# A change to a kernel

A Trainium2 kernel in raw Bass for eight cores. Each change is traced through the code before it is run; then its result is given, and at the end why.

## The inputs

From the reference program:

~~~python
kernel_name = 'mk_prb_d1_jaxref_1024_84a341'
def setup_inputs(seed: int = 0):
    np.random.seed(seed)
    _w = jnp.asarray
    def _L0_attn_setup():
        import jax, jax.numpy as jnp
        import numpy as np
        SCALE = 1024 ** (-0.5)
        key = jax.random.key(seed)
        ks = jax.random.split(key, 5)
        b, s, d = (4, 4096, 1024)
        x = jax.random.normal(ks[0], (b, s, d), dtype=jnp.float32)
        w_std = (2.0 / (d + d)) ** 0.5
        Wq = jax.random.normal(ks[1], (d, d), dtype=jnp.float32) * w_std
        Wk = jax.random.normal(ks[2], (d, d), dtype=jnp.float32) * w_std
        Wv = jax.random.normal(ks[3], (d, d), dtype=jnp.float32) * w_std
        Wr = jax.random.normal(ks[4], (d, d), dtype=jnp.float32) * w_std
        return {'x': x, 'Wq': Wq, 'Wk': Wk, 'Wv': Wv, 'Wr': Wr}
    _L0_attn_in = _L0_attn_setup()
    def _L0_ffn_setup():
        import jax, jax.numpy as jnp
        import numpy as np
        HIDDEN = 1024
        INNER = 4096
        def _weight_quant(w):
            scale = 1.0 / jnp.clip(jnp.mean(jnp.abs(w)), 1e-05)
            wq = jnp.clip(jnp.round(w * scale), -1.0, 1.0) / scale
            return w + jax.lax.stop_gradient(wq - w)
        def _act_quant(x):
            scale = 127.0 / jnp.clip(jnp.max(jnp.abs(x), axis=-1, keepdims=True), 1e-05)
            xq = jnp.clip(jnp.round(x * scale), -128.0, 127.0) / scale
            return x + jax.lax.stop_gradient(xq - x)
        def _bitlinear(x, w):
            return jnp.einsum('bsi,oi->bso', _act_quant(x), _weight_quant(w))
        key = jax.random.key(seed)
        k0, k1, k2, k3 = jax.random.split(key, 4)
        x = jax.random.normal(k0, (4, 2048, HIDDEN), dtype=jnp.float32)
        w_gate = jax.random.normal(k1, (INNER, HIDDEN), dtype=jnp.float32) / np.sqrt(HIDDEN)
        w_up = jax.random.normal(k2, (INNER, HIDDEN), dtype=jnp.float32) / np.sqrt(HIDDEN)
        w_down = jax.random.normal(k3, (HIDDEN, INNER), dtype=jnp.float32) / np.sqrt(INNER)
        return {'x': x, 'w_gate': w_gate, 'w_up': w_up, 'w_down': w_down}
    _L0_ffn_in = _L0_ffn_setup()
    _d = {
        "L0_attn_x": _L0_attn_in["x"],
        "L0_attn_Wq": _L0_attn_in["Wq"],
        "L0_attn_Wk": _L0_attn_in["Wk"],
        "L0_attn_Wv": _L0_attn_in["Wv"],
        "L0_attn_Wr": _L0_attn_in["Wr"],
        "L0_ffn_w_gate": _L0_ffn_in["w_gate"],
        "L0_ffn_w_up": _L0_ffn_in["w_up"],
        "L0_ffn_w_down": _L0_ffn_in["w_down"],
    }
    _x0 = _d["L0_attn_x"]
    _d["L0_attn_x"] = jax.random.normal(jax.random.fold_in(jax.random.key(seed), 1), (16, 2048, 1024), dtype=_x0.dtype)
    del _x0
    return _d
~~~

## The kernel

This version passes the check below. Parts that the changes do not touch are left out, as marked.

~~~python
import numpy as np
import concourse.bass as bass
import concourse.mybir as mybir
from concourse.bass_utils import run_bass_kernel_spmd
from contextlib import ExitStack
F32 = mybir.dt.float32
BF16 = mybir.dt.bfloat16
FP8 = mybir.dt.float8e4
AF = mybir.ActivationFunctionType
ALU = mybir.AluOpType
AX = mybir.AxisListType
B = 2
S = 2048
D = 1024
I = 4096
TP = 128
NTB = S // TP
NT = B * NTB
SCALE = float(D) ** -0.5
EPS = 1e-5
# ... lines 21 to 27 stand in the diff
bn mv ln rstd xn16 tn xnT xnT_st
q q_max q_exp q_rec q_w2 q_sum gq
k p_max p_exp p_rec p_w2 k_sum gk_row gk_mm gk_col
cv_wq cv_wk cv_wv cv_wr wabs ws_red ws_mm ws_mean ws_inv
t_round t_low tern
wp0 wp1 wc0 wc1 wc_st0 wc_st1 wc_ld
xq_ld0 xq_ld1 xc xm xinv xs cgu xr xi tx xiT
gu g h hm hx hinv hs hr hq hq_st
hq_ld0 hq_ld1 th hqT xt_ld0 xt_ld1 xr_ld0 xr_ld1 c z cd d y y_st0 y_st1""".split()
def build_nc():
    nc = bass.Bass("TRN2", target_bir_lowering=False, dynamic_dma_scratch_size=2048)
    x_h = nc.dram_tensor("x", [NT * TP, D], F32, kind="ExternalInput").ap()
    wq_h = nc.dram_tensor("wq", [D, D], F32, kind="ExternalInput").ap()
    wk_h = nc.dram_tensor("wk", [D, D], F32, kind="ExternalInput").ap()
    wvT_h = nc.dram_tensor("wvT", [D, D], F32, kind="ExternalInput").ap()
    wr_h = nc.dram_tensor("wr", [D, D], F32, kind="ExternalInput").ap()
    wgT_h = nc.dram_tensor("wgT", [D, I], F32, kind="ExternalInput").ap()
    wuT_h = nc.dram_tensor("wuT", [D, I], F32, kind="ExternalInput").ap()
    wdT_h = nc.dram_tensor("wdT", [I, D], F32, kind="ExternalInput").ap()
    y_h = nc.dram_tensor("y", [NT * TP, D], F32, kind="ExternalOutput").ap()
    xnT_h = nc.dram_tensor("xnT_s", [NT * TP, D], BF16, kind="Internal").ap()
    hq_h = nc.dram_tensor("hq_s", [NT * TP, I], BF16, kind="Internal").ap()
    wc1_h = nc.dram_tensor("wc1_s", [128, 8 * D], BF16, kind="Internal").ap()
    def sb(name, shape, dtype, off_kb):
        return nc.alloc_sbuf_tensor_at(name, shape, dtype, offset=int(off_kb * KB)).ap()
# ... lines 53 to 62 left out
    wmean = sb("wmean", [128, 4], F32, 4.21875)
    winv = sb("winv", [128, 4], F32, 4.25)
    gkcol = sb("gkcol", [128, 16], F32, 4.28125)
    bnst = cut(sb("bnst", [128, 24], F32, 4.34375), 2, 12)
    hm4 = sb("hm4", [128, 4], F32, 4.4375)
    mv = sb("mv", [128, 2 * NT], F32, 4.46875)
    cgu = sb("cgu", [128, 2 * NT], F32, 4.71875)
    def column(name, i):
        return sb(name, [128, NT], F32, 4.96875 + 0.125 * i)
    lnv, rstd, qneg, qsum, qrec = [column(n, i) for i, n in enumerate(
        ("lnv", "rstd", "qneg", "qsum", "qrec"))]
    pneg, psum_, prec, xmax, xinv, xsc = [column(n, 5 + i) for i, n in enumerate(
        ("pneg", "psum_", "prec", "xmax", "xinv", "xsc"))]
    hmax, hinv, hsc, cdv = [column(n, 11 + i) for i, n in enumerate(
        ("hmax", "hinv", "hsc", "cdv"))]
    wg8 = sb("wg8", [128, 8 * I], FP8, 8.25)
    wu8 = sb("wu8", [128, 8 * I], FP8, 40.25)
    wq_sb = sb("wq_sb", [128, 8 * D], BF16, 40.25)
# ... lines 81 to 87 stand in the diff
    h_sb = sb("h_sb", [128, I], F32, 120.25)
    wk_sb = [sb("wk0_sb", [128, 8 * D], BF16, 136.25), sb("wk1_sb", [128, 8 * D], BF16, 40.25)]
    wc_sb = sb("wc_sb", [128, 8 * D], BF16, 136.25)
    wring = cut(sb("wring", [128, NW * D], F32, 152.25), NW, D)
    xring = cut(sb("xring", [128, 4 * D], F32, 176.25), 4, D)
    tlow = cut(sb("tlow", [128, 2 * D], BF16, 192.25), 2, D)
    junk = sb("junk", [128, D], BF16, 196.25)
    gqbc = cut(sb("gqbc", [128, 2 * D], F32, 198.25), 2, D)
    e_sb = cut(sb("e_sb", [128, 2 * D], F32, 206.25), 2, D)
    w2 = cut(sb("w2", [128, 2 * D], BF16, 214.25), 2, D)
    xc = sb("xc", [128, D], F32, 198.25)
    g_sb = cut(sb("g_sb", [128, 2 * 512], F32, 202.25), 2, 512)
    xi = sb("xi", [128, D], BF16, 206.25)
# ... lines 101 to 103 left out
    hqT_b = sb("hqT_b", [128, I], BF16, 8.25)
    P01 = nc.alloc_psum_tensor("P01", [128, D], F32).ap()
    P23 = nc.alloc_psum_tensor("P23", [128, D], F32).ap()
    P45 = nc.alloc_psum_tensor("P45", [128, D], F32).ap()
# ... lines 108 to 110 left out
    pair = [P01, P23]
# ... lines 112 to 114 left out
    def half(ap, i):
        return ap[:, i * 512:(i + 1) * 512]
    def blk(ap, k):
        return ap[:, k * 128:(k + 1) * 128]
    def col(ap, t):
        return ap[:, t:t + 1]
    def on_slot(n, t):
        return 16 * (t // n + 1)
    def hqT_home(q):
        return hqT_b if q >= NT - LAG and (q - (NT - LAG)) % 2 == 0 else hqT_a
    def piece_order():
        out = [("wq", k) for k in range(8)]
        for t in range(NT):
            out.append(("absg", t))
            if 18 <= t < 26:
                out.append(("wk", t - 18))
        for t in range(NT):
            out.append(("absu", t))
            if 3 <= t < 11:
# ... lines 134 to 149 stand in the diff
    POS = {p: i for i, p in enumerate(PIECES)}
# ... lines 151 to 157 stand in the diff
            return wvT_h[k * 128:(k + 1) * 128, :]
        if kind == "wr":
            return wr_h[(k % 8) * 128:(k % 8 + 1) * 128, :]
# ... lines 161 to 171 stand in the diff
    def piece_at(p):
        i = POS[p]
        return wring[i % NW], "w_ld%d" % (i % NW), 16 * (i // NW + 1)
    with ExitStack() as stack:
        M = {n: stack.enter_context(nc.semaphore(n)) for n in EVENTS}
        block = stack.enter_context(nc.Block())
        def sync_prog(e):
            pos = [0]
            def pieces_through(p):
                while pos[0] <= POS[p]:
                    i = pos[0]
                    if i >= NW:
                        name, value = piece_freed(PIECES[i - NW])
                        e.wait_ge(M[name], value)
                    e.dma_start(out=wring[i % NW], in_=piece_src(PIECES[i])).then_inc(
                        M["w_ld%d" % (i % NW)], 16)
                    pos[0] += 1
# ... lines 189 to 195 left out
            def down_loads(q):
# ... lines 197 to 199 left out
                else:
                    e.wait_ge(M["k_sum"], NT)
                    e.wait_ge(M["wc_st%d" % s], 4 * 16)
                    e.wait_ge(M["xnT_st"], 16 * NT)
                e.dma_start(out=xt[s], in_=xnT_h[rows(q), :]).then_inc(M["xt_ld%d" % s], 16)
                if q >= 2:
                    e.wait_ge(M["y_st%d" % s], on_slot(2, q - 2))
                e.dma_start(out=xring[2 + s], in_=x_h[rows(q), :]).then_inc(M["xr_ld%d" % s], 16)
                e.wait_ge(M["hq_st"], 16 * (q + 1))
                for r in range(4):
                    if 4 * q + r >= 2:
                        e.wait_ge(M["th"], 4 * q + r - 1)
                    e.dma_start(out=hqr[r % 2], in_=hq_h[rows(q), r * D:(r + 1) * D]).then_inc(
                        M["hq_ld%d" % (r % 2)], 16)
# ... lines 214 to 230 stand in the diff
            e.wait_ge(M["y_st1"], 16 * NTB)
        def gpsimd_prog(e):
            e.iota(iotat[:], [[1, 128]], channel_multiplier=-1,
                   allow_small_or_imprecise_dtypes=True).then_inc(M["iota"], 1)
        def vector_prog(e):
            e.memset(ones_b[:], 1.0).then_inc(M["consts"], 1)
            e.memset(ones_f[:], 1.0).then_inc(M["consts"], 1)
            e.memset(epsv[:], EPS).then_inc(M["consts"], 1)
            e.memset(magv[:], MAGIC).then_inc(M["consts"], 1)
            e.wait_ge(M["iota"], 1)
            e.tensor_single_scalar(ident[:], iotat[:], 0.0, ALU.is_equal).then_inc(M["consts"], 1)
            def moments(t):
                xb = xring[t % 4]
                e.wait_ge(M["x_ld%d" % (t % 4)], on_slot(4, t))
                for i in range(2):
                    e.bn_stats(bnst[t % 2][:, 6 * i:6 * i + 6], half(xb, i)).then_inc(M["bn"], 1)
                e.wait_ge(M["bn"], 2 * t + 2)
                e.bn_aggr(mv[:, 2 * t:2 * t + 2], bnst[t % 2]).then_inc(M["mv"], 1)
            def normalise(t):
                e.wait_ge(M["rstd"], t + 1)
                if t >= 2:
                    e.wait_ge(M["tn"], t - 1)
                e.tensor_scalar(xn16[t % 2], xring[t % 4], col(mv, 2 * t), col(rstd, t),
                                ALU.subtract, ALU.mult).then_inc(M["xn16"], 1)
            def to_bf16(p, home, event, scale):
                slot, sem, value = piece_at(p)
                e.wait_ge(M[sem], value)
                e.tensor_scalar_mul(home, slot, scale).then_inc(M[event], 1)
            def query_max(t):
                e.wait_ge(M["q"], t + 1)
                e.reduce_max(col(qneg, t), pair[t % 2][:], axis=AX.X,
                             negate=True).then_inc(M["q_max"], 1)
            def query_weighted(t):
                e.wait_ge(M["q_exp"], t + 1)
                e.reciprocal(col(qrec, t), col(qsum, t)).then_inc(M["q_rec"], 1)
# ... lines 266 to 268 left out
                e.scalar_tensor_tensor(w2[t % 2], pair[t % 2][:], col(qrec, t), e_sb[t % 2],
                                       ALU.mult, ALU.mult).then_inc(M["q_w2"], 1)
            def key_weight(n):
                b, k = divmod(n, 8)
                slot, sem, value = piece_at(("wk", n))
                e.wait_ge(M[sem], value)
                e.wait_ge(M["gq"], b + 1)
                e.tensor_tensor(wk_sb[b][:, k * D:(k + 1) * D], slot, gqbc[b],
                                ALU.mult).then_inc(M["cv_wk"], 1)
            def key_max(t):
                e.wait_ge(M["k"], t + 1)
                e.reduce_max(col(pneg, t), pair[t % 2][:], axis=AX.X,
                             negate=True).then_inc(M["p_max"], 1)
            def key_weighted(t):
                e.wait_ge(M["p_exp"], t + 1)
                e.reciprocal(col(prec, t), col(psum_, t)).then_inc(M["p_rec"], 1)
                e.wait_ge(M["p_rec"], t + 1)
                if t >= 2:
                    e.wait_ge(M["k_sum"], t - 1)
                else:
                    e.wait_ge(M["q_sum"], NT)
                e.scalar_tensor_tensor(w2[t % 2], pair[t % 2][:], col(prec, t), e_sb[t % 2],
                                       ALU.mult, ALU.mult).then_inc(M["p_w2"], 1)
            def weight_sum(i):
                e.wait_ge(M["wabs"], 32 * (i + 1))
                e.reduce_sum(col(wred, i), wsum[:, 32 * i:32 * i + 32],
                             axis=AX.X).then_inc(M["ws_red"], 1)
            def weight_mean(i):
                e.wait_ge(M["ws_mm"], i + 1)
                e.tensor_scalar(col(wmean, i), P7f[:, 0:1], 1.0 / (I * D), 1e-5, ALU.mult,
                                ALU.max).then_inc(M["ws_mean"], 1)
                e.wait_ge(M["ws_mean"], i + 1)
                e.reciprocal(col(winv, i), col(wmean, i)).then_inc(M["ws_inv"], 1)
            def ternary(kind, k):
                n = {"rndg": 0, "rndu": 32, "rndd": 64}[kind] + k
                slot, _, _ = piece_at((kind, k))
                e.wait_ge(M["t_round"], n + 1)
                if n >= 2:
                    e.wait_ge(M["tern"], n - 1)
                e.tensor_scalar(tlow[n % 2], slot, MAGIC, 1.0, ALU.subtract,
                                ALU.min).then_inc(M["t_low"], 1)
                if kind == "rndd":
# ... lines 311 to 317 stand in the diff
                                    saturate=False).then_inc(M["tern"], 1)
            def key_total(b):
                e.wait_ge(M["gk_mm"], b + 1)
                e.tensor_scalar_mul(gkcol[:, 8 * b:8 * b + 8], P6f[:, 0:8],
# ... lines 322 to 342 stand in the diff
            weight_sum(0)
            for t in range(NT):
# ... lines 345 to 373 stand in the diff
                                ALU.subtract, ALU.mult).then_inc(M["xc"], 1)
                e.wait_ge(M["xc"], t + 1)
                e.reduce_max(col(xmax, t), xc[:], axis=AX.X,
                             apply_absolute_value=True).then_inc(M["xm"], 1)
                e.wait_ge(M["xm"], t + 1)
                e.tensor_scalar(col(xinv, t), col(xmax, t), 1e-5, 1.0 / 127.0, ALU.max,
# ... lines 380 to 387 stand in the diff
                e.wait_ge(M["xr"], t + 1)
# ... lines 389 to 412 stand in the diff
                e.scalar_tensor_tensor(h_sb[:, jj * 512:(jj + 1) * 512], half(P23, jj % 2),
                                       col(cgu, 2 * t + 1), g_sb[n % 2], ALU.mult,
                                       ALU.mult).then_inc(M["h"], 1)
                if jj % 2 == 1:
                    r = jj // 2
                    e.wait_ge(M["h"], n + 1)
                    e.reduce_max(hm4[:, r:r + 1], h_sb[:, r * D:(r + 1) * D], axis=AX.X,
                                 apply_absolute_value=True).then_inc(M["hm"], 1)
            def quantise_h(t):
                e.wait_ge(M["hm"], 4 * t + 4)
                e.reduce_max(col(hmax, t), hm4[:], axis=AX.X).then_inc(M["hx"], 1)
                e.wait_ge(M["hx"], t + 1)
                e.tensor_scalar(col(hinv, t), col(hmax, t), 1e-5, 1.0 / 127.0, ALU.max,
                                ALU.mult).then_inc(M["hinv"], 1)
                e.wait_ge(M["hinv"], t + 1)
                e.reciprocal(col(hsc, t), col(hinv, t)).then_inc(M["hs"], 1)
# ... lines 429 to 431 left out
                for r in range(4):
                    hr = h_sb[:, r * D:(r + 1) * D]
                    e.tensor_scalar(hr, hr, col(hsc, t), MAGIC, ALU.mult,
                                    ALU.add).then_inc(M["hr"], 1)
                    e.wait_ge(M["hr"], 4 * t + r + 1)
                    e.tensor_scalar_sub(hq[:, r * D:(r + 1) * D], hr, MAGIC).then_inc(M["hq"], 1)
            def add_rows(q, i):
                if i == 0:
                    e.wait_ge(M["xr_ld%d" % (q % 2)], on_slot(2, q))
                    e.tensor_scalar_mul(col(cdv, q), col(hinv, q), wmean[:, 2:3]).then_inc(M["cd"], 1)
                e.wait_ge(M["c"], 2 * q + i + 1)
                xr = half(xring[2 + q % 2], i)
                e.tensor_tensor(xr, xr, half(P45, i), ALU.add).then_inc(M["z"], 1)
            def add_down(q):
                e.wait_ge(M["cd"], q + 1)
                for i in range(2):
                    e.wait_ge(M["d"], 2 * q + i + 1)
                    e.wait_ge(M["z"], 2 * q + i + 1)
# ... lines 450 to 474 stand in the diff
            for q in range(NT - LAG, NT):
                add_rows(q, 0)
                add_rows(q, 1)
                add_down(q)
        def scalar_prog(e):
            e.preload_act_table_set("natural_log_exp_and_others")
            def x_load(t):
                if t >= 4:
                    e.wait_ge(M["xn16"], t - 3)
                e.dma_start(out=xring[t % 4], in_=x_h[rows(t), :]).then_inc(
                    M["x_ld%d" % (t % 4)], 16)
            def inv_std(t):
                e.wait_ge(M["mv"], t + 1)
                e.activation(col(lnv, t), col(mv, 2 * t + 1), AF.Ln,
                             bias=epsv[:, 0:1]).then_inc(M["ln"], 1)
                e.wait_ge(M["ln"], t + 1)
                e.activation(col(rstd, t), col(lnv, t), AF.Exp, scale=-0.5).then_inc(M["rstd"], 1)
            def rows_out(t):
                e.wait_ge(M["tn"], t + 1)
                e.copy(xnT[t], tbank[t % 2][:]).then_inc(M["xnT"], 1)
            def rows_store(t):
                e.wait_ge(M["xnT"], t + 1)
                e.dma_start(out=xnT_h[rows(t), :], in_=xnT[t]).then_inc(M["xnT_st"], 16)
            def query_exp(t):
# ... lines 499 to 501 left out
                e.activation(e_sb[t % 2], pair[t % 2][:], AF.Exp, bias=col(qneg, t),
                             accum_out=col(qsum, t)).then_inc(M["q_exp"], 1)
            def key_exp(t):
                e.wait_ge(M["p_max"], t + 1)
                if t >= 2:
                    e.wait_ge(M["p_w2"], t - 1)
                e.activation(e_sb[t % 2], pair[t % 2][:], AF.Exp, bias=col(pneg, t),
                             accum_out=col(psum_, t)).then_inc(M["p_exp"], 1)
            def query_total(b):
                e.wait_ge(M["q_sum"], NTB * (b + 1))
                e.copy(gqbc[b], P45[:]).then_inc(M["gq"], 1)
            def key_row(b):
                e.wait_ge(M["k_sum"], NTB * (b + 1))
                e.copy(gqbc[b][0:1, :], P45[0:1, :]).then_inc(M["gk_row"], 1)
            def sum_abs(n):
                slot, sem, value = piece_at((("absg", "absu", "absd")[n // 32], n % 32))
                e.wait_ge(M[sem], value)
                if n:
                    e.wait_ge(M["wabs"], n)
                e.activation(junk[:], slot, AF.Abs, accum_out=col(wsum, n)).then_inc(M["wabs"], 1)
            def round_piece(n):
                i = n // 32
                slot, sem, value = piece_at((("rndg", "rndu", "rndd")[i], n % 32))
                e.wait_ge(M["ws_inv"], i + 1)
# ... lines 526 to 549 stand in the diff
                    query_total(1)
                if t == 17:
                    key_row(0)
                key_exp(t)
                sum_abs(32 + t)
# ... lines 555 to 568 stand in the diff
                    e.wait_ge(M["gu"], 8 * (t - 1))
                e.copy(xiT[t % 2], P7[:]).then_inc(M["xiT"], 1)
            def silu(t, jj):
                n = 8 * t + jj
                e.wait_ge(M["gu"], n + 1)
                if n >= 2:
                    e.wait_ge(M["h"], n - 1)
                e.activation(g_sb[n % 2], half(P01, jj % 2), AF.Silu,
                             scale=col(cgu, 2 * t)).then_inc(M["g"], 1)
            def hqT_out(q, r):
                e.wait_ge(M["th"], 4 * q + r + 1)
                if q:
                    e.wait_ge(M["d"], 2 * q if q < NT - LAG else 2 * (q - 1))
                e.copy(hqT_home(q)[:, r * D:(r + 1) * D], P6[:]).then_inc(M["hqT"], 1)
            def hq_store(t):
                e.wait_ge(M["hq"], 4 * t + 4)
                e.dma_start(out=hq_h[rows(t), :], in_=hq[:]).then_inc(M["hq_st"], 16)
            def y_store(q):
                e.wait_ge(M["y"], 2 * q + 2)
                e.dma_start(out=y_h[rows(q), :], in_=xring[2 + q % 2]).then_inc(
                    M["y_st%d" % (q % 2)], 16)
# ... lines 590 to 600 stand in the diff
                        hq_store(t - 1)
                    if jj == 2 and q >= 1:
# ... lines 603 to 617 stand in the diff
                    hqT_out(q, r)
                y_store(q - 1)
            y_store(NT - 1)
        def tensor_prog(e):
            e.wait_ge(M["consts"], NCONST)
            def turned(bank, of, event):
                for k in range(8):
                    inst = e.transpose(blk(bank, k), blk(of, k), ident[:])
                inst.then_inc(M[event], 1)
            def turn_rows(t):
                e.wait_ge(M["xn16"], t + 1)
                if t >= 2:
                    e.wait_ge(M["xnT"], t - 1)
# ... lines 631 to 636 stand in the diff
                                        start=(k == 0), stop=(k == 7))
                inst.then_inc(M[event], 1)
            def query(t):
                e.wait_ge(M["xnT"], t + 1)
                if t >= 2:
                    e.wait_ge(M["q_w2"], t - 1)
                project(t, wq_sb, "q")
            def key(t):
                e.wait_ge(M["p_w2"] if t >= 2 else M["q_w2"], t - 1 if t >= 2 else NT - 1 + t)
                if t % NTB == 0:
                    e.wait_ge(M["cv_wk"], 8 * (t // NTB + 1))
                project(t, wk_sb[t // NTB], "k")
            def total(t, event):
                for i in range(2):
                    inst = e.matmul(half(P45, i), ones_b[:], half(w2[t % 2], i),
                                    start=(t % NTB == 0), stop=(t % NTB == NTB - 1))
                inst.then_inc(M[event], 1)
# ... lines 654 to 658 left out
            def key_sum(t):
                e.wait_ge(M["p_w2"], t + 1)
                if t == 0:
                    e.wait_ge(M["gq"], 2)
                if t == NTB:
                    e.wait_ge(M["gk_row"], 1)
                total(t, "k_sum")
            def weight_total(i):
                e.wait_ge(M["ws_red"], i + 1)
                e.matmul(P7f[:, 0:1], ones_f[:], col(wred, i), start=True,
                         stop=True).then_inc(M["ws_mm"], 1)
            def key_column(b):
                e.wait_ge(M["gk_row"], b + 1)
                for k in range(8):
                    inst = e.matmul(P6f[:, k:k + 1], blk(gqbc[b], k)[0:1, :], ones_f[0:1, 0:1],
# ... lines 674 to 684 stand in the diff
                key(t)
                if t == 0:
                    query_sum(NT - 1)
                else:
                    key_sum(t - 1)
                if t == 1:
                    weight_total(0)
                if t == 18:
                    key_column(0)
# ... lines 694 to 725 stand in the diff
                for k in range(8):
                    c = k * I + jj * 512
                    e.matmul(half(P01, jj % 2), blk(xiT[t % 2], k), wg8[:, c:c + 512],
                             start=(k == 0), stop=(k == 7))
                    inst = e.matmul(half(P23, jj % 2), blk(xiT[t % 2], k), wu8[:, c:c + 512],
                                    start=(k == 0), stop=(k == 7))
                inst.then_inc(M["gu"], 1)
            def turn_hidden(q, r):
                e.wait_ge(M["hq_ld%d" % (r % 2)], 16 * (2 * q + r // 2 + 1))
                if 4 * q + r:
                    e.wait_ge(M["hqT"], 4 * q + r)
                turned(P6, hqr[r % 2], "th")
            def rows_times_joint(q, i):
# ... lines 739 to 744 left out
                for k in range(8):
                    c = k * D + i * 512
                    inst = e.matmul(half(P45, i), blk(xt[q % 2], k), wc_sb[:, c:c + 512],
                                    start=(k == 0), stop=(k == 7))
                inst.then_inc(M["c"], 1)
            def down(q, turn_next):
                e.wait_ge(M["hqT"], 4 * q + 4)
                home = hqT_home(q)
                for i in range(2):
                    e.wait_ge(M["z"], 2 * q + i + 1)
                    for k in range(32):
                        c = k * D + i * 512
                        inst = e.matmul(half(P45, i), blk(home, k), wd8[:, c:c + 512],
                                        start=(k == 0), stop=(k == 31))
                        if k == 31:
                            inst.then_inc(M["d"], 1)
# ... lines 761 to 773 stand in the diff
                    if jj == 4 and t + 1 < NT:
                        turn_xi(t + 1)
                    if q >= 0 and jj in (5, 6):
                        rows_times_joint(q, jj - 5)
                if q == 0:
                    e.wait_ge(M["tern"], 96)
                if q >= 0:
                    down(q, t == NT - 1)
            for q in range(NT - LAG, NT):
                rows_times_joint(q, 0)
                rows_times_joint(q, 1)
                down(q, q + 1 < NT)
# ... lines 786 to 792 left out
def kernel(L0_attn_x, L0_attn_Wq, L0_attn_Wk, L0_attn_Wv, L0_attn_Wr,
           L0_ffn_w_gate, L0_ffn_w_up, L0_ffn_w_down):
    x = np.ascontiguousarray(np.asarray(L0_attn_x, dtype=np.float32))
    wq = np.ascontiguousarray(np.asarray(L0_attn_Wq, dtype=np.float32))
    wk = np.ascontiguousarray(np.asarray(L0_attn_Wk, dtype=np.float32))
    wvT = np.ascontiguousarray(np.asarray(L0_attn_Wv, dtype=np.float32).T)
    wr = np.ascontiguousarray(np.asarray(L0_attn_Wr, dtype=np.float32))
# ... lines 800 to 802 left out
    if not _NC_CACHE:
        _NC_CACHE.append(build_nc())
    nc = _NC_CACHE[0]
    in_maps = []
    for c in range(8):
        in_maps.append({
            "x": np.ascontiguousarray(x[2 * c:2 * c + 2].reshape(NT * TP, D)),
            "wq": wq, "wk": wk, "wvT": wvT, "wr": wr,
# ... lines 811 to 815 left out
~~~

## The check

Each version is built for the chip and then run in the instruction-level simulator with its race detector on. The run must end, and the outputs must be finite and agree with the reference within bounds. A version can fail by a data race, a semaphore race, a deadlock, NaN or inf, wrong values, a read of memory that it has not written, or a refusal by the build. The simulator fills memory that was never written with NaN and refuses most reads of bytes that still belong to an earlier tile.

## Change 1, to the kernel above

~~~diff
--- before.py
+++ after.py
@@ -21,7 +21,7 @@
 KB = 1024
 MAGIC = 1.5 * 2.0 ** 23
 NW = 6
-LAG = 5
+LAG = 9
 NCONST = 5
 EVENTS = """iota consts
 x_ld0 x_ld1 x_ld2 x_ld3 w_ld0 w_ld1 w_ld2 w_ld3 w_ld4 w_ld5
@@ -81,7 +81,7 @@
     xn16 = cut(sb("xn16", [128, 2 * D], BF16, 56.25), 2, D)
     xnT = cut(sb("xnT", [128, NT * D], BF16, 72.25), NT, D)
     wvT_sb = sb("wvT_sb", [128, 8 * D], BF16, 72.25)
-    wr_sb = [sb("wr0_sb", [128, 8 * D], BF16, 88.25), sb("wr1_sb", [128, 8 * D], BF16, 104.25)]
+    wr_sb = sb("wr_sb", [128, 8 * D], BF16, 88.25)
     wd8 = sb("wd8", [128, 32 * D], FP8, 72.25)
     hqT_a = sb("hqT_a", [128, I], BF16, 104.25)
     hq = sb("hq", [128, I], BF16, 112.25)
@@ -134,16 +134,15 @@
                 out.append(("wk", t + 5))
             if t >= 2:
                 out.append(("rndg", t - 2))
-            if 17 <= t < 25:
-                out.append(("wv", t - 17))
-            if 24 <= t:
-                out.append(("wr", t - 24))
-        out += [("rndg", 30), ("rndg", 31)] + [("rndu", k) for k in range(8)]
-        out += [("wr", 8 + k) for k in range(8)]
-        for m in range(8):
-            out.append(("wq2", m))
-            out += [("rndu", 8 + 3 * m + i) for i in range(3)]
-        out += [("absd", k) for k in range(32)]
+        out += [("rndg", 30), ("rndg", 31)] + [("rndu", k) for k in range(32)]
+        for jj in range(8):
+            out += [("wv", jj), ("wr", jj), ("absd", jj)]
+        for b in range(2):
+            for jj in range(8):
+                out += [("wq2", 8 * b + jj), ("absd", 8 + 16 * b + jj)]
+            if b == 0:
+                for jj in range(8):
+                    out += [("wr", 8 + jj), ("absd", 16 + jj)]
         out += [("rndd", k) for k in range(32)]
         return out
     PIECES = piece_order()
@@ -151,7 +150,7 @@
     def piece_src(p):
         kind, k = p
         if kind in ("wq", "wq2"):
-            return wq_h[k * 128:(k + 1) * 128, :]
+            return wq_h[(k % 8) * 128:(k % 8 + 1) * 128, :]
         if kind == "wk":
             return wk_h[(k % 8) * 128:(k % 8 + 1) * 128, :]
         if kind == "wv":
@@ -161,11 +160,11 @@
         if kind in ("absd", "rndd"):
             return wdT_h[k * 128:(k + 1) * 128, :]
         w = wgT_h if kind in ("absg", "rndg") else wuT_h
-        return w[(k // 4) * 128:(k // 4 + 1) * 128, (k % 4) * D:(k % 4 + 1) * D]
+        return w[(k % 8) * 128:(k % 8 + 1) * 128, (k // 8) * D:(k // 8 + 1) * D]
     def piece_freed(p):
         kind, k = p
         return {"wq": ("cv_wq", k + 1), "wk": ("cv_wk", k + 1), "wv": ("cv_wv", k + 1),
-                "wr": ("cv_wr", k + 1), "wq2": ("wc1", 2 * k + 2),
+                "wr": ("cv_wr", k + 1), "wq2": ("wc%d" % (k // 8), 2 * (k % 8) + 2),
                 "absg": ("wabs", k + 1), "absu": ("wabs", 32 + k + 1), "absd": ("wabs", 64 + k + 1),
                 "rndg": ("t_low", k + 1), "rndu": ("t_low", 32 + k + 1),
                 "rndd": ("t_low", 64 + k + 1)}[kind]
@@ -214,17 +213,17 @@
                 if q == NTB - 1:
                     e.wait_ge(M["c"], 2 * NTB)
                     e.dma_start(out=wc_sb[:], in_=wc1_h[:, :]).then_inc(M["wc_ld"], 16)
-            pieces_through(("wr", 15))
+            pieces_through(("absu", 8))
             x_again(0)
             x_again(1)
             pieces_through(("rndu", 31))
             for t in range(NT + LAG):
                 if t + 2 < NT:
                     x_again(t + 2)
-                if t < 2:
-                    pieces_through(("absd", 16 * t + 15))
-                elif t < 5:
-                    pieces_through(("rndd", min(31, 11 * (t - 2) + 10)))
+                if 1 <= t < 5:
+                    pieces_through(("absd", 8 * t - 1))
+                elif 5 <= t < 9:
+                    pieces_through(("rndd", 8 * (t - 5) + 7))
                 if t >= LAG:
                     down_loads(t - LAG)
             e.wait_ge(M["y_st0"], 16 * NTB)
@@ -311,7 +310,7 @@
                     home = wd8[:, k * D:(k + 1) * D]
                 else:
                     w8 = wg8 if kind == "rndg" else wu8
-                    c = (k // 4) * I + (k % 4) * D
+                    c = (k % 8) * I + (k // 8) * D
                     home = w8[:, c:c + D]
                 e.wait_ge(M["t_low"], n + 1)
                 e.tensor_scalar_max(home, tlow[n % 2], -1.0,
@@ -322,21 +321,25 @@
                                     1.0 / SCALE).then_inc(M["gk_col"], 1)
                 e.wait_ge(M["gk_col"], b + 1)
             def value_out(n):
-                b, k = divmod(n, 8)
-                to_bf16(("wr", n), wr_sb[b][:, k * D:(k + 1) * D], "cv_wr", col(gkcol, n))
+                k = n % 8
+                to_bf16(("wr", n), wr_sb[:, k * D:(k + 1) * D], "cv_wr", col(gkcol, n))
             moments(0)
             normalise(0)
             moments(1)
+            for k in range(4):
+                to_bf16(("wq", k), wq_sb[:, k * D:(k + 1) * D], "cv_wq", SCALE)
             normalise(1)
-            for k in range(8):
+            moments(2)
+            for k in range(4, 8):
                 to_bf16(("wq", k), wq_sb[:, k * D:(k + 1) * D], "cv_wq", SCALE)
-            moments(2)
+            normalise(2)
+            moments(3)
             for t in range(NT):
                 query_max(t)
                 if t + 3 < NT:
-                    moments(t + 3)
-                if t + 2 < NT:
-                    normalise(t + 2)
+                    normalise(t + 3)
+                if t + 4 < NT:
+                    moments(t + 4)
                 query_weighted(t)
                 if 18 <= t < 26:
                     key_weight(t - 18)
@@ -345,29 +348,13 @@
                 key_max(t)
                 if t == 1:
                     weight_mean(0)
+                if t >= 3:
+                    ternary("rndg", t - 3)
+                key_weighted(t)
                 if 3 <= t < 11:
                     key_weight(t + 5)
-                if t >= 3:
-                    ternary("rndg", t - 3)
                 if t == 19:
                     key_total(0)
-                if t == 17:
-                    e.wait_ge(M["xnT_st"], 16 * NT)
-                if 17 <= t < 25:
-                    k = t - 17
-                    to_bf16(("wv", k), wvT_sb[:, k * D:(k + 1) * D], "cv_wv", 1.0)
-                if 24 <= t:
-                    value_out(t - 24)
-                key_weighted(t)
-            weight_sum(1)
-            for k in (29, 30, 31):
-                ternary("rndg", k)
-            weight_mean(1)
-            for k in range(8):
-                ternary("rndu", k)
-            key_total(1)
-            for n in range(8, 16):
-                value_out(n)
             def quantise_x(t):
                 e.wait_ge(M["xq_ld%d" % (t % 2)], on_slot(2, t))
                 e.tensor_scalar(xc[:], xring[t % 2], col(mv, 2 * t), col(rstd, t),
@@ -380,8 +367,6 @@
                                 ALU.mult).then_inc(M["xinv"], 1)
                 e.wait_ge(M["xinv"], t + 1)
                 e.reciprocal(col(xsc, t), col(xinv, t)).then_inc(M["xs"], 1)
-                e.tensor_scalar_mul(cgu[:, 2 * t:2 * t + 2], wmean[:, 0:2],
-                                    col(xinv, t)).then_inc(M["cgu"], 1)
                 e.wait_ge(M["xs"], t + 1)
                 e.tensor_scalar(xc[:], xc[:], col(xsc, t), MAGIC, ALU.mult,
                                 ALU.add).then_inc(M["xr"], 1)
@@ -389,24 +374,28 @@
                 if t:
                     e.wait_ge(M["tx"], t)
                 e.tensor_scalar_sub(xi[:], xc[:], MAGIC).then_inc(M["xi"], 1)
-            for m in range(8):
-                slot, sem, value = piece_at(("wq2", m))
+            def row_scales(t):
+                e.tensor_scalar_mul(cgu[:, 2 * t:2 * t + 2], wmean[:, 0:2],
+                                    col(xinv, t)).then_inc(M["cgu"], 1)
+            def joint_out(b, m):
+                slot, sem, value = piece_at(("wq2", 8 * b + m))
                 e.wait_ge(M[sem], value)
-                e.wait_ge(M["wp0"], m + 1)
-                for i in range(2):
-                    c = m * D + i * 512
-                    e.tensor_tensor(wc_sb[:, c:c + 512], half(slot, i), half(P01, i),
-                                    ALU.add).then_inc(M["wc0"], 1)
-                e.wait_ge(M["wp1"], m + 1)
-                if m >= 2:
+                if b == 1 and m >= 2:
                     e.wait_ge(M["wc_st%d" % (m % 2)], on_slot(2, m - 2))
                 for i in range(2):
-                    e.tensor_tensor(half(w2[m % 2], i), half(slot, i), half(P23, i),
-                                    ALU.add).then_inc(M["wc1"], 1)
-                for i in range(3):
-                    ternary("rndu", 8 + 3 * m + i)
-                if m == 5:
-                    quantise_x(0)
+                    home = wc_sb[:, m * D:(m + 1) * D] if b == 0 else w2[m % 2]
+                    e.wait_ge(M["wp%d" % b], 2 * m + i + 1)
+                    e.tensor_tensor(half(home, i), half(slot, i), half(P45, i),
+                                    ALU.add).then_inc(M["wc%d" % b], 1)
+            weight_sum(1)
+            quantise_x(0)
+            weight_mean(1)
+            row_scales(0)
+            for k in (29, 30, 31):
+                ternary("rndg", k)
+            key_total(1)
+            for k in range(8):
+                ternary("rndu", k)
             def hidden(t, jj):
                 n = 8 * t + jj
                 e.wait_ge(M["g"], n + 1)
@@ -450,25 +439,29 @@
                     xr = half(xring[2 + q % 2], i)
                     e.scalar_tensor_tensor(xr, half(P45, i), col(cdv, q), xr, ALU.mult,
                                            ALU.add).then_inc(M["y"], 1)
-            rnd = [0]
             for t in range(NT):
                 q = t - LAG
-                if t == 2:
-                    weight_sum(2)
                 for jj in range(8):
+                    step = 8 * t + jj
                     hidden(t, jj)
-                    if jj == 1:
-                        if t == 2:
-                            weight_mean(2)
-                        if t + 1 < NT:
-                            quantise_x(t + 1)
+                    if jj == 1 and t + 1 < NT:
+                        quantise_x(t + 1)
+                        row_scales(t + 1)
+                    if t == 0 and jj < 6:
+                        for k in range(4):
+                            ternary("rndu", 8 + 4 * jj + k)
+                    if t in (1, 3):
+                        value_out(4 * (t - 1) + jj)
+                    if t in (2, 4):
+                        joint_out(t // 2 - 1, jj)
+                    if step == 39:
+                        weight_sum(2)
+                    if step == 40:
+                        weight_mean(2)
+                    if 42 <= step < 74:
+                        ternary("rndd", step - 42)
                     if q >= 0 and jj in (5, 6):
                         add_rows(q, jj - 5)
-                    if 2 <= t < 5 and jj >= 2:
-                        for _ in range(2):
-                            if rnd[0] < min(32, 11 * (t - 1)):
-                                ternary("rndd", rnd[0])
-                                rnd[0] += 1
                 quantise_h(t)
                 if q >= 0:
                     add_down(q)
@@ -526,24 +519,37 @@
                 e.wait_ge(M[sem], value)
                 e.activation(slot, slot, AF.Identity, scale=col(winv, i),
                              bias=magv[:, 0:1]).then_inc(M["t_round"], 1)
+            def value_in(k):
+                slot, sem, value = piece_at(("wv", k))
+                e.wait_ge(M[sem], value)
+                e.copy(wvT_sb[:, k * D:(k + 1) * D], slot).then_inc(M["cv_wv"], 1)
+            def joint_store(m):
+                e.wait_ge(M["wc1"], 2 * m + 2)
+                e.dma_start(out=wc1_h[:, m * D:(m + 1) * D], in_=w2[m % 2]).then_inc(
+                    M["wc_st%d" % (m % 2)], 16)
             for t in range(4):
                 x_load(t)
             e.wait_ge(M["consts"], NCONST)
-            for t in range(3):
-                inv_std(t)
-                if t < 2:
-                    rows_out(t)
+            inv_std(0)
+            inv_std(1)
+            rows_out(0)
+            x_load(4)
+            inv_std(2)
+            rows_out(1)
+            x_load(5)
+            inv_std(3)
+            x_load(6)
             for t in range(NT):
                 if t == 17:
                     query_total(0)
                 query_exp(t)
-                if t + 3 < NT:
-                    inv_std(t + 3)
                 if t + 2 < NT:
                     rows_out(t + 2)
+                if t + 7 < NT:
+                    x_load(t + 7)
+                if t + 4 < NT:
+                    inv_std(t + 4)
                 sum_abs(t)
-                if t + 4 < NT:
-                    x_load(t + 4)
                 rows_store(t)
             for t in range(NT):
                 if t == 1:
@@ -555,14 +561,8 @@
                 if t >= 2:
                     round_piece(t - 2)
             key_row(1)
-            for n in range(30, 40):
-                round_piece(n)
-            for m in range(8):
-                for i in range(3):
-                    round_piece(40 + 3 * m + i)
-                e.wait_ge(M["wc1"], 2 * m + 2)
-                e.dma_start(out=wc1_h[:, m * D:(m + 1) * D], in_=w2[m % 2]).then_inc(
-                    M["wc_st%d" % (m % 2)], 16)
+            round_piece(30)
+            round_piece(31)
             def xi_out(t):
                 e.wait_ge(M["tx"], t + 1)
                 if t >= 2:
@@ -590,11 +590,16 @@
             e.wait_ge(M["cgu"], 1)
             e.preload_act_table_set("silu_and_others")
             xi_out(0)
-            done = [0, 0]
+            for k in range(8):
+                round_piece(32 + k)
             for t in range(NT):
                 q = t - LAG
                 for jj in range(8):
+                    step = 8 * t + jj
                     silu(t, jj)
+                    if t == 0 and jj < 6:
+                        for k in range(4):
+                            round_piece(40 + 4 * jj + k)
                     if q >= 0 and jj < 4:
                         hqT_out(q, jj)
                     if jj == 1 and t:
@@ -603,15 +608,16 @@
                         y_store(q - 1)
                     if jj == 4 and t + 1 < NT:
                         xi_out(t + 1)
-                    if t < 2:
-                        for _ in range(2):
-                            sum_abs(64 + done[0])
-                            done[0] += 1
-                    if 2 <= t < 5 and jj >= 1:
-                        for _ in range(2):
-                            if done[1] < min(32, 11 * (t - 1)):
-                                round_piece(64 + done[1])
-                                done[1] += 1
+                    if t == 1:
+                        value_in(jj)
+                    if 1 <= t < 5:
+                        sum_abs(64 + 8 * (t - 1) + jj)
+                    if t == 4 and jj:
+                        joint_store(jj - 1)
+                    if step == 40:
+                        joint_store(7)
+                    if 41 <= step < 73:
+                        round_piece(64 + step - 41)
             hq_store(NT - 1)
             for q in range(NT - LAG, NT):
                 for r in range(4):
@@ -631,6 +637,8 @@
                 turned(tbank[t % 2], xn16[t % 2], "tn")
             def project(t, w, event):
                 for k in range(8):
+                    if event == "q" and t == 0:
+                        e.wait_ge(M["cv_wq"], k + 1)
                     for i in range(2):
                         c = k * D + i * 512
                         inst = e.matmul(half(pair[t % 2], i), blk(xnT[t], k), w[:, c:c + 512],
@@ -674,11 +682,11 @@
                                     start=True, stop=True)
                 inst.then_inc(M["gk_mm"], 1)
             turn_rows(0)
-            e.wait_ge(M["cv_wq"], 8)
+            turn_rows(1)
             for t in range(NT):
-                if t + 1 < NT:
-                    turn_rows(t + 1)
                 query(t)
+                if t + 2 < NT:
+                    turn_rows(t + 2)
                 if t:
                     query_sum(t - 1)
             for t in range(NT):
@@ -694,32 +702,35 @@
             key_sum(NT - 1)
             weight_total(1)
             key_column(1)
-            e.wait_ge(M["cv_wv"], 8)
-            for m in range(8):
-                for b in range(2):
+            def joint(b, m):
+                if m == 0:
+                    e.wait_ge(M["cv_wv"], 8)
                     e.wait_ge(M["cv_wr"], 8 * (b + 1))
+                    e.wait_ge(M["gk_row"], 2)
+                for i in range(2):
                     if m:
-                        e.wait_ge(M["wc%d" % b], 2 * m)
-                    else:
-                        e.wait_ge(M["p_w2"], NT - 1 + b)
-                    for i in range(2):
-                        for k in range(8):
-                            c = k * D + i * 512
-                            inst = e.matmul(half(pair[b], i),
-                                            wvT_sb[:, k * D + m * 128:k * D + (m + 1) * 128],
-                                            wr_sb[b][:, c:c + 512], start=(k == 0), stop=(k == 7))
+                        e.wait_ge(M["wc%d" % b], 2 * m - 1 + i)
+                    elif b:
+                        e.wait_ge(M["wc0"], 15 + i)
+                    for k in range(8):
+                        c = k * D + i * 512
+                        inst = e.matmul(half(P45, i),
+                                        wvT_sb[:, k * D + m * 128:k * D + (m + 1) * 128],
+                                        wr_sb[:, c:c + 512], start=(k == 0), stop=(k == 7))
                     inst.then_inc(M["wp%d" % b], 1)
             def turn_xi(t):
                 e.wait_ge(M["xi"], t + 1)
                 if t:
                     e.wait_ge(M["xiT"], t)
-                if t <= 3:
-                    e.wait_ge(M["ws_mean"], 3 if t == 3 else 2)
+                if t in (0, 6):
+                    e.wait_ge(M["ws_mean"], 2 if t == 0 else 3)
                 turned(P7, xi, "tx")
             def gate_up(t, jj):
                 n = 8 * t + jj
                 if jj == 0:
                     e.wait_ge(M["xiT"], t + 1)
+                if t == 0 and jj % 2 == 0:
+                    e.wait_ge(M["tern"], 40 + 4 * jj)
                 if n >= 2:
                     e.wait_ge(M["g"], n - 1)
                     e.wait_ge(M["h"], n - 1)
@@ -761,13 +772,13 @@
                         if turn_next and k % 16 == 15:
                             turn_hidden(q + 1, 2 * i + k // 16)
             turn_xi(0)
-            e.wait_ge(M["tern"], 64)
-            e.wait_ge(M["wc1"], 16)
             for t in range(NT):
                 q = t - LAG
                 for jj in range(8):
                     gate_up(t, jj)
-                    if t == 2 and jj == 0:
+                    if t in (2, 4):
+                        joint(t // 2 - 1, jj)
+                    if t == 5 and jj == 0:
                         weight_total(2)
                     if q >= 0 and jj < 4:
                         turn_hidden(q, jj)
~~~

### Trace

1. The hunks, in diff order.
- `LAG` goes 5 → 9: `hqT_home`, the sync loop and the tail.
- `wr_sb` becomes one 16 KB buffer at 88.25.
- `piece_order`, `piece_src`, `piece_freed`: wv, wr, wq2 and absd move into the FFN phase, wq2 has 16 pieces, and gate/up pieces run row-first.
- sync: `x_again(0)` follows `("absu", 8)`; absd at t=1..4, rndd at t=5..8.
- vector: `ternary` home; `value_out` uses one buffer; prologue and loop order of moments/normalise; the key loop loses wv, wr and the `xnT_st` wait; `row_scales` and `joint_out` are new; the FFN loop is rescheduled.
- scalar: `value_in`, `joint_store`, new x prologue, rounding and abs sums by step.
- tensor: `project` waits `cv_wq` per k; two turns ahead; `joint` in P45; new waits in `turn_xi` and `gate_up`; the waits on `tern` 64 and `wc1` 16 go.

2. First phase: can it stall? Vector runs `normalise(0)`, `moments(1)`, four wq pieces, `normalise(1)`, `moments(2)`, four more, `normalise(2)`, `moments(3)`. ACT runs `inv_std(0)`, `inv_std(1)`, `rows_out(0)`, `x_load(4)` (xn16≥1), `inv_std(2)`, `rows_out(1)`, `x_load(5)`, `inv_std(3)`, `x_load(6)` (xn16≥3). Each wait between these two engines names something earlier on the other.
- Middle trip t=10: `normalise(13)` needs rstd 14, from `inv_std(13)` in ACT trip 9, which needs `moments(13)` in vector trip 9. It also needs tn≥12, from `turn_rows(11)` after `query(9)`.
- Last trips: guards `t + 3 < NT` and `t + 4 < NT` stop at 31. No cycle.
- Does `moments(t+4)` overwrite `bnst` too early? `normalise(t+3)` waits rstd t+4, which follows mv t+4, so the aggregate of t+2 has been read.

3. `project` at t=0 waits `cv_wq` k+1 before block k. Later queries follow on the same PE queue, so the removed `cv_wq` 8 is replaced.

4. Key phase to FFN. `weight_sum(1)` needs wabs 64, reached in ACT trip 31. `quantise_x(0)` overwrites `xc` at 198.25, which is `gqbc[0]`: PE's `key_column(0)` finished before `key_total(0)` passed `gk_mm` 1. `weight_mean(1)` waits `ws_mm` 2, from `weight_total(1)` after `key_sum(31)`. `turn_xi(0)` waits ws_mean 2 before overwriting P7. ACT's `cgu` 1 comes from `row_scales(0)`, ahead of the ternaries. Rounds 30 and 31 precede that ACT wait, so nothing closes a loop.

5. Gate/up mapping. Piece k covers rows 128·(k%8), columns 1024·(k//8), and its home is (k%8)·I + (k//8)·D. Pieces 0..7 fill columns 0..1023 for all rows, which serve jj 0 and 1. `gate_up` waits tern 40, 48, 56, 64 at jj 0, 2, 4, 6; vector supplies 8 beforehand and 4 after each of jj 0..5, so 16 after jj 1 and 32 after jj 5. The counts meet.

6. `joint`. `inst.then_inc(M["wp%d" % b], 1)` is now inside the `i` loop: 16 increments per b. `joint_out` waits 2m+i+1, and `joint` waits `wc` 2m−1+i, the reader of that same half for m−1. For b=1, m=0 the wait is wc0 15+i. For b=0, m=0 `gk_row` 2 clears P45 of the key total. Bank and counts agree.

7. One `wr_sb`. `value_out(8..15)` at t=3 rewrites it. `joint_out(0,7)` on vector at t=2 had waited wp0 16, so PE's reads are done. `joint(1,0)` waits cv_wr 16. Rndd ternaries overwrite wvT and wr from step 42, after `joint_out(1,7)` at step 39 waited wp1 16.

8. `joint_store(m)` waits wc1 2m+2 and runs one step behind (m=7 at step 40). `joint_out(1,m)` waits `wc_st` for m≥2: m=2 waits 16, m=7 waits 48. Ordered.

9. Ring and sync. Steps t=1..4 bring wv/wr/absd, then wq2/absd, wr/absd, wq2/absd, matching the consumers. `weight_sum(2)` at step 39 needs wabs 96, whose last sum is ACT step 39. `weight_total(2)` follows `gate_up(5,0)`, which waited xiT 6, so P7 is free; `turn_xi(6)` waits ws_mean 3. Rndd finishes at step 73, before `down(0)` at t=9. No deadlock appears.

10. LAG 9: q=23, 25, … use `hqT_b` over wg8. `turn_hidden(23, …)` comes in `down(22, True)` after `gate_up(31,7)`, so PE has finished wg8; q=25 waits d≥48, which is q=23 done. Closed.

11. The removed `e.wait_ge(M["xnT_st"], 16 * NT)`. xnT occupies 72.25..136.25, row tile t at 72.25+2t. `rows_store` does `e.dma_start(out=xnT_h[rows(t), :], in_=xnT[t])` with xnT_st += 16: 32 asynchronous reads of that region. In the old code vector waited 512 at t=17 before any overwrite. What waits now before the region is rewritten?
- `hidden(0,0)` writes `h_sb[:, 0:512]` at 120.25..122.25, exactly `xnT[24]`. Its wait is g≥1, from `silu(0,0)`, from gu≥1, from PE. None of them waits on xnT_st.
- `value_in(0)` at t=1 writes `wvT_sb` at 72.25, which is `xnT[0]`. ACT waits only for the wv piece. ACT issued the store, but issue is not completion: the Trainium skill's DMA page says only the full semaphore increment tells that a transfer is done.
- The wait that remains is in `down_loads` for q<2, on sync at t=9, long after both writes.

12. Could another chain cover it? PE's reads of xnT are ordered before the writes through gu, but the DMA reads are not PE's. The piece loads wait only on `piece_freed`, which names no store. The body of `x_again` is left out; its xring loads precede `quantise_x(0)`, so an xnT_st wait there would order everything. No printed line shows one, and the later explicit wait in `down_loads` would then be redundant on the same queue.

13. Weighing. Counts, PSUM reuse and progress close. The certain gap on the printed lines is the DMA reads of xnT against the write of `h_sb` in `hidden(0,0)`, then `hq`, `wvT_sb` and `wr_sb`. Elapsed time would keep the values right, but the race detector needs an order. The forecast is a data race, first met at `hidden(0,0)` over `xnT[24]`, with the unseen `x_again` as the main doubt.

Verdict before the run: it fails with a data race (chance of passing: 24 in 100).

### Result

The version failed with a data race.

~~~text
RaceCondition: Single-core race (core 0)
WRITE(h_sb_83) without proper synchronization with prior op READ(xnT_77) that updates xnT_st to 400, but this WRITE only waited on xnT_st >= 384. The prior op is SDMA packets on HWDGE queue of Activation (qActDynamicHW) engines 0,1,2,3,4,5,6,7,8,9,10,11,12,13,14,15 (#56 on engine 0).
Prior Instruction I-5191 : ACT DMACopy out=[dt.bfloat16@xnT_s_set+3145728:[[1024, 128], [1, 1024]]] in=[dt.bfloat16@xnT_77_set+24576:[[32768, 128], [1, 1024]]] queue=qActDynamicHW mode=Copy oob_is_err=True cce_op=AluOpType.bypass single_packet=False ant_dge_precooked=True  update:S[xnT_st]+=16
Current Instruction I-2099 : DVE TensorScalarPtr out=[dt.float32@h_sb_83_set:[[4096, 128], [1, 512]]] in=[dt.float32@P23_set:[[1024, 128], [1, 512]], dt.float32@cgu_57_set+1:[[64, 128], [1, 1]], dt.float32@g_sb_95_set:[[1024, 128], [1, 512]]] op0=AluOpType.mult reverse0=False op1=AluOpType.mult reverse1=False apply_transpose=False is_tensor_scalar_addr=False is_scalar_tensor_tensor=True is_tensor_tensor_scan=False negate_second_output=False  update:S[h]++1
~~~

## Trying a fix

Step 11 found it: the READ is `rows_store(24)`, raising `xnT_st` to 400; the WRITE is `hidden(0, 0)`. Its 384 is 24 stores issued before `x_load(31)` on ACT's rings, whose landing `moments(31)` awaits. Vector must wait 512 before the region's first rewrite, covering later writers too.

~~~diff
--- before.py
+++ after.py
@@ -388,4 +388,5 @@
                     e.tensor_tensor(half(home, i), half(slot, i), half(P45, i),
                                     ALU.add).then_inc(M["wc%d" % b], 1)
+            e.wait_ge(M["xnT_st"], 16 * NT)
             weight_sum(1)
             quantise_x(0)
~~~

The wait for 512 puts all 32 store reads before `hidden(0, 0)`, `hq` and `value_out`; `value_in(0)` on ACT inherits it, since `silu(1, 0)` waits for `h` 7. No deadlock follows, because ACT issues every `rows_store` in its query loop, before the key loop. The counts of `joint`, the ring and the tail close on the printed lines. The remaining risk is a second fault in left-out lines that this race hid. Chance of passing: 86 in 100.

The patched version passed the check.

The run confirms that the wait for 512 closes the fault on the simulator; the patched version was not run on a chip. It cures the fault. "Vector must wait 512" is too strong: ACT could wait before `silu(0, 0)`. Placed directly before `hidden(0, 0)`, the wait would leave `weight_sum(1)` and `quantise_x(0)` free to overlap the last stores.

## Why change 1 failed

The Trainium skill's DMA page decides it: only the full semaphore count says that a DMA has finished, and ACT having issued the store orders nothing. Before the change, vector's full wait at t == 17 of the key loop stood ahead of every rewrite of the region. Without such a wait, on vector or on an engine that vector's write follows, the chip has no guarantee; with the key phase between store and write, corruption there is unclear and not run.

The trace in hindsight. The forecast was right, by the real cause; step 11 decided it with `hidden(0,0)` over `xnT[24]`.

Steps 11 and 12 missed a partial order: trip 24 of ACT's query loop issues `x_load(31)` before `rows_store(24)`, and in each ring a later packet's write comes after an earlier packet's read. `moments(31)` waits for that load, so the stores of `xnT[0..23]` have been read before vector's later writes.

Step 13 therefore goes too far where it adds `hq`, `wvT_sb` and `wr_sb` to the certain gap: they lie over `xnT[20..23]`, `xnT[0..7]` and `xnT[8..15]`. Of the buffers it names, `h_sb` alone lies over `xnT[24..31]`. Step 11's second case, `value_in(0)` over `xnT[0]`, is likewise ordered, since it follows vector's writes through h; the patched version also orders it by the full count.

Step 1 is wrong that absd moves into the FFN phase: it was already loaded and summed there, at t = 0 and 1. Steps 11 and 12 rested partly on the unseen body of `x_again`; the result settles that it orders no full `xnT_st` count of 512 before the `h_sb` write. "Elapsed time would keep the values right" in step 13 is not run.

To carry over. When phases are rescheduled and a wait leaves with the block it stood in, list every later write into the memory that wait guarded, and look for another path that puts the DMA's read of those bytes before each of them; waits on the compute readers do not cover a DMA that reads the same bytes. A later load on the same rings, once its full count has been waited for, covers the reads of the stores issued before it, not those of stores issued after it.
